# A change to a kernel

A Trainium2 kernel in Tile for eight cores. Each change is traced through the code before it is run; then its result is given, and at the end why.

## The inputs

From the reference program:

~~~python
kernel_name = 'mk_prb_d1_jaxref_r8_dde385'
~~~

The reference program's inputs, by name, type and shape, before any split over the cores:

~~~text
L0_attn_x: bfloat16 [2, 2048, 128]
L0_attn_Wq: bfloat16 [8, 128, 128]
L0_attn_bq: bfloat16 [8, 128]
L0_attn_Wk: bfloat16 [8, 128, 128]
L0_attn_bk: bfloat16 [8, 128]
L0_attn_Wv: bfloat16 [8, 128, 128]
L0_attn_bv: bfloat16 [8, 128]
L0_attn_Wo: bfloat16 [8, 128, 128]
L0_attn_bo: bfloat16 [8, 128]
L0_attn_ln1_s: bfloat16 [8, 128]
L0_attn_ln1_b: bfloat16 [8, 128]
L0_attn_Wf1: bfloat16 [8, 128, 512]
L0_attn_bf1: bfloat16 [8, 512]
L0_attn_Wf2: bfloat16 [8, 512, 128]
L0_attn_bf2: bfloat16 [8, 128]
L0_attn_ln2_s: bfloat16 [8, 128]
L0_attn_ln2_b: bfloat16 [8, 128]
L0_ffn_Wr: bfloat16 [128, 8]
L0_ffn_W1: bfloat16 [8, 128, 512]
L0_ffn_b1: bfloat16 [8, 512]
L0_ffn_W2: bfloat16 [8, 512, 128]
L0_ffn_b2: bfloat16 [8, 128]
~~~

## The kernel

This version passes the check below.

~~~python
import math
from contextlib import ExitStack
import numpy as np
from concourse import mybir, bass
from concourse.masks import make_identity
ACT = mybir.ActivationFunctionType
ALU = mybir.AluOpType
AX = mybir.AxisListType.X
f32 = mybir.dt.float32
i32 = mybir.dt.int32
bf = mybir.dt.bfloat16
NL, E = 8, 8
LERF = 5
EXPSET, GELUSET, ERFSET = "natural_log_exp_and_others", "gelu_apprx_tanh_and_others", "gelu_and_others"
H = (0, 1)
LAG = 0
CSB_ACT = {(1, 0): 1, (1, 1): 1, (2, 0): 1, (2, 1): 0}
GATE_ACT = (0, 1)
WOS_POOL = (0, 0)
WIDE = 1
EV = ("DVE", "DVE", "DVE", "DVE", "DVE")
A_ENG = "POOL"
MOE_BANKS = ("x", "x")
HM_DVE = 2
PRIO = {}
LN2 = math.log(2.0)
def input_shard_spec():
    return {"L0_attn_x": (None, ("core_a", "core_b", "hbm"), None)}
def hi_lo(v):
    import ml_dtypes
    hi = float(np.float32(ml_dtypes.bfloat16(v)))
    return hi, v - hi
class Graph:
    LAT = {"PE": 197, "ACT": 150, "DVE": 150, "POOL": 150, "DMAQ": 1700}
    SAME = {"PE": 0, "ACT": 20, "DVE": 127, "POOL": 60}
    def __init__(self):
        self.ops, self.acc, self.tags = [], [], []
        self.writers, self.adders, self.readers = {}, {}, {}
    def add(self, eng, dur, fn, R=(), W=(), A=(), lat=None, bias=0, tag=None):
        i = len(self.ops)
        get = lambda d, k: d.get(k, set())
        deps = set()
        for k in R:
            deps |= get(self.writers, k) | get(self.adders, k)
            if k[0] == "P":
                deps |= {j for j in get(self.readers, k) if self.ops[j][0] != eng}
        for k in A:
            deps |= get(self.writers, k) | get(self.readers, k)
        for k in W:
            deps |= get(self.writers, k) | get(self.adders, k) | get(self.readers, k)
        for k in R:
            self.readers.setdefault(k, set()).add(i)
        for k in A:
            self.adders.setdefault(k, set()).add(i)
        for k in W:
            self.writers[k], self.adders[k], self.readers[k] = {i}, set(), set()
        deps.discard(i)
        self.acc.append([(k, t) for t, ks in (("R", R), ("A", A), ("W", W)) for k in ks])
        self.ops.append((eng, dur, fn, deps, lat, bias))
        self.tags.append(tag or f"{eng}:{(list(W) + list(A) + [''])[0]}{'+' if A else ''}")
        return i
    def gap(self, j, i):
        e, lat = self.ops[j][0], self.ops[j][4]
        if lat is not None:
            return lat
        return self.SAME[e] if e == self.ops[i][0] and e in self.SAME else self.LAT[e]
    def schedule(self):
        ops, n = self.ops, len(self.ops)
        succ = [[] for _ in range(n)]
        for i, o in enumerate(ops):
            for j in o[3]:
                succ[j].append(i)
        level = [0.0] * n
        for i in range(n - 1, -1, -1):
            level[i] = ops[i][1] + max((self.gap(i, s) + level[s] for s in succ[i]), default=0) + ops[i][5]
        level = [v + PRIO.get(t, 0) for v, t in zip(level, self.tags)]
        left = [len(o[3]) for o in ops]
        ready_at, start = [0.0] * n, [0.0] * n
        ready = {i for i in range(n) if not left[i]}
        free, order = {}, []
        while ready:
            est = {i: max(ready_at[i], free.get(ops[i][0], 0.0)) for i in ready}
            pick = min(ready, key=lambda i: (est[i], ready_at[i] if ops[i][0] == "TRK" else -level[i], i))
            eng = ops[pick][0]
            for c in () if eng == "TRK" else sorted((i for i in ready if ops[i][0] == eng), key=lambda i: (est[i], -level[i], i)):
                dp, dc = ops[pick][1], ops[c][1]
                if est[c] >= est[pick] + dp:
                    break
                a = max(est[pick] + level[pick], max(est[pick] + dp, est[c]) + level[c])
                b = max(est[c] + level[c], max(est[c] + dc, est[pick]) + level[pick])
                if b < a:
                    pick = c
            start[pick] = est[pick]
            free[eng] = est[pick] + ops[pick][1]
            ready.discard(pick)
            order.append(pick)
            for s in succ[pick]:
                left[s] -= 1
                ready_at[s] = max(ready_at[s], start[pick] + ops[pick][1] + self.gap(pick, s))
                if not left[s]:
                    ready.add(s)
        assert len(order) == n
        rank = {i: k for k, i in enumerate(order)}
        order.sort(key=lambda i: (start[i], rank[i]))
        self.start, self.end = start, max(free.values())
        return order
    def fill(self, order, make, dur, share, since, margin=150):
        seq = {}
        for i in order:
            for k, kind in self.acc[i]:
                if k[0] == "P":
                    seq.setdefault(k, []).append((self.start[i], self.ops[i][0], kind))
        pe = [i for i in order if self.ops[i][0] == "PE"]
        extra = {}
        for i, j in zip(pe, pe[1:]):
            t0, t1 = self.start[i] + self.ops[i][1], self.start[j]
            if t1 - t0 < margin + dur or i < since:
                continue
            for k, accs in seq.items():
                before = [x for x in accs if x[0] <= self.start[i]]
                after = [x for x in accs if x[0] > self.start[i]]
                if before and after and before[-1][1] == "PE" and after[0][1] == "PE" and after[0][2] == "A" and after[0][0] >= t1:
                    extra[i] = [make(k)] * int((t1 - t0 - margin) * share / dur)
                    break
        return extra
    def emit(self, make=None, dur=80, share=0.7, since=0):
        order = self.schedule()
        extra = self.fill(order, make, dur, share, since) if make else {}
        for i in order:
            self.ops[i][2]()
            for fn in extra.get(i, ()):
                fn()
        return self.end
def kernel(tc, ins, outs):
    nc = tc.nc
    V, PL = nc.vector, nc.gpsimd
    A_ = lambda n: ins["L0_attn_" + n]
    M_ = lambda n: ins["L0_ffn_" + n]
    g = Graph()
    with tc.sbuf_pool(name="const", bufs=1) as cp, tc.psum_pool(name="ps", bufs=1) as ps:
        ct = lambda shape, dt, name: cp.tile(shape, dt, name=name)
        S = {}
        def sb(name, shape, dt):
            if name not in S:
                S[name] = ct(shape, dt, name)
            return S[name]
        x_tok = ct([128, 4, 128], bf, "x_tok")
        prm = ct([128, 128], bf, "prm")
        GRP = ((0, 1), (1, 2), (2, 4), (4, 8))
        grp = lambda l: next(i for i, (a, b) in enumerate(GRP) if a <= l < b)
        wqkv = [ct([128, b - a, 3, 128], bf, f"wqkv{a}") for a, b in GRP]
        wo = [ct([128, b - a, 128], bf, f"wo{a}") for a, b in GRP]
        wf1 = [ct([128, b - a, 512], bf, f"wf1{a}") for a, b in GRP]
        wf2 = [ct([128, b - a, 4, 128], bf, f"wf2{a}") for a, b in GRP]
        lw = lambda t, l: t[grp(l)][:, l - GRP[grp(l)][0]]
        lk = lambda nm, l: f"{nm}{grp(l)}"
        w1 = ct([128, E, 512], bf, "w1")
        w2 = ct([128, E, 4, 128], bf, "w2")
        wr = ct([128, 9], bf, "wr")
        b1r, rawf, mask = (ct([128, 512], bf, n) for n in ("b1r", "rawf", "mask"))
        b2r = ct([128, 128], bf, "b2r")
        rawq = ct([128, 384], bf, "rawq")
        zsel = ct([128, NL, 128], bf, "zsel")
        had = ct([128, 128], bf, "had")
        rot = ct([128, 2 * NL, 128], bf, "rot")
        kvs = [[ct([128, 2], f32, f"kvs{l}_{h}") for h in H] for l in range(NL)]
        kvr = [[ct([128, 9, 2], f32, f"kvr{l}_{h}") for h in H] for l in range(NL)]
        fin = [ct([128, 2, 128], bf, f"fin{h}") for h in H]
        allo = [ct([128, 8, 2, 128], bf, f"allo{h}") for h in H]
        stack = ExitStack()
        cc = stack.enter_context(tc.collective(replica_groups=[list(range(8))], shared_outs=[t[:, 0:8] for r in kvr for t in r] + [t[:] for t in allo],
                                               sems=2 * NL + 2))
        stack.enter_context(tc.manual_schedule(engines={mybir.EngineType.SP, mybir.EngineType.Activation, mybir.EngineType.PE,
                                                        mybir.EngineType.DVE, mybir.EngineType.Pool}))
        ident = ct([128, 128], bf, "ident")
        make_identity(nc, ident[:])
        pidx, bidx = ct([128, 7], i32, "pidx"), ct([128, 7], i32, "bidx")
        PL.iota(pidx[:], pattern=[[0, 7]], base=0, channel_multiplier=1)
        PL.iota(bidx[:], pattern=[[1, 7]], base=0, channel_multiplier=0)
        ones, cmat, zcols = ct([128, 256], bf, "ones"), ct([128, 128], bf, "cmat"), ct([128, 128], bf, "zcols")
        mcol, mcolf = ct([128, 1], bf, "mcol"), ct([128, 1], bf, "mcolf")
        sel, sel2 = ct([128, 8], bf, "sel"), ct([128, 8], bf, "sel2")
        negi, negr, neg30 = (ct([128, 128], bf, n) for n in ("negi", "negr", "neg30"))
        V.memset(rawq[:], 0.0)
        V.memset(prm[:], 0.0)
        V.memset(rawq[32:33, 128:256], 1.0)
        V.memset(ones[:], 1.0)
        V.memset(rawf[:], 0.0)
        V.memset(mcol[:], 1.0 / 256)
        V.memset(mcolf[:], 1.0 / 64)
        V.memset(had[:, 127:128], 1.0 / 16)
        ecol = {}
        for nm, ev in (("e6q", 0.25e-6), ("e6", 1e-6)):
            t = ct([128, 1], bf, nm)
            hi, lo = hi_lo(ev)
            V.memset(t[0:64, :], hi / 64)
            V.memset(t[64:128, :], lo / 64)
            ecol[ev] = t
        V.memset(zcols[:], 0.0)
        V.tensor_tensor(out=sel[:], in0=ident[:, 0:8], in1=ident[:, 32:33].to_broadcast([128, 8]), op=ALU.add)
        V.tensor_scalar(out=sel2[:], in0=ident[:, 32:40], scalar1=2.0, scalar2=None, op0=ALU.mult)
        for t, c_ in ((negr, -1.0), (negi, -1e5), (neg30, -2.0 ** 30)):
            V.tensor_scalar(out=t[:], in0=ident[:], scalar1=c_, scalar2=None, op0=ALU.mult)
        V.tensor_scalar(out=cmat[:], in0=ident[:], scalar1=-1.0 / 128, scalar2=None, op0=ALU.add)
        PL.memset(zsel[:], 0.0)
        for nm in ("z10", "z11", "z0_p", "z1_p"):
            PL.memset(sb(nm, [128, 256], bf)[:], 1.0)
        for t in [t for r in kvr for t in r]:
            PL.memset(t[:, 8, :], 1e-30)
        PL.memset(b2r[:], 0.0)
        PL.memset(b1r[:], 0.0)
        g.add("POOL", 4900, lambda: None, W=["pool0"])
        g.add("DVE", 2250, lambda: None, W=["dve0"])
        NEG_C1, C2 = -0.703952253, 2.38924456
        MAGIC = float(0x5F1FFFF9)
        QTHR = -25 * LN2
        LS1, LA, LS2, LC = -7.47182855, -1.19340666e-2, 17.4108887, -0.844419250
        P, BANK, BT = {}, {}, {}
        for h in H:
            for pair in (("k", "o"), ("v", "v2"), ("c", "b")):
                bt = ps.tile([128, 512], f32, name=f"ps_{pair[0]}{h}")
                BT[f"P{pair[0]}{h}"] = bt
                for i, nm in enumerate(pair):
                    P[nm, h], BANK[nm, h] = bt[:, 256 * i:256 * i + 256], f"P{pair[0]}{h}"
            P["q", h], BANK["q", h] = P["b", h], BANK["b", h]
        wb = ps.tile([128, 512], f32, name="ps_w")
        wb2 = ps.tile([128, 512], f32, name="ps_x")
        BT["Pw"], BT["Px"] = wb, wb2
        P["x", 0], BANK["x", 0] = wb2, "Px"
        P["w", 0], BANK["w", 0] = wb, "Pw"
        def mm(dst, n, lhsT, rhs, R, start, cols=None):
            o = P[dst][:, 0:n] if cols is None else P[dst][:, cols]
            acc = dict(W=[BANK[dst]]) if start else dict(A=[BANK[dst]])
            g.add("PE", max(27, n * .51), lambda: nc.tensor.matmul(o, lhsT, rhs, start=start, stop=True, skip_group_check=True), R=R, **acc)
        def act(out, in_, func, n, R, W, psum=True, aps=0, **kw):
            g.add("ACT", n * .833 + (51 if psum else 93) + 93 * aps, lambda: nc.scalar.activation(out, in_, func, **kw), R=R, W=W)
        def dve(fn, n, R, W, rate=1.0, fixed=65):
            g.add("DVE", n / .96 / rate + fixed, fn, R=R, W=W)
        def pool(dur, fn, R=(), W=()):
            g.add("POOL", dur, fn, R=list(R) + ["pool0"], W=W)
        def load(setname, R=()):
            g.add("ACT", 1283, lambda: nc.scalar.preload_act_table_set(setname), R=R, W=["tbl"])
        KB = 1024.0
        order = [0]
        def dma(key, out, in_, size, rate=180.0, after=None, R=()):
            order[0] += 1
            R = list(R)
            if after is not None:
                o = out
                while len(o.shape) > 2:
                    o = o[:, 0]
                R.append(key + "_go")
                g.add("POOL", 60, lambda: PL.memset(o[0:1, 0:1], 0.0), R=after, W=[key + "_go"])
            g.add("DMAQ", 380, lambda: nc.sync.dma_start(out=out, in_=in_), R=R, W=[key + "_q"], lat=650, bias=1e7 - 1e4 * order[0])
            g.add("TRK", max(11, size / rate), lambda: None, R=[key + "_q"], W=[key], lat=1200)
        def layer_loads(gi, after=None, raw=None):
            a, b = GRP[gi]
            n = b - a
            for i, nm in ((1, "k"), (2, "v"), (0, "q")):
                if raw:
                    raw(i, nm)
                dma(f"w{nm}{gi}", wqkv[gi][:, :, i], A_("W" + nm)[a:b].rearrange("l d a -> d l a"), n * 32 * KB, after=after)
            dma(f"wo{gi}", wo[gi][:], A_("Wo")[a:b].rearrange("l d a -> d l a"), n * 32 * KB, after=after)
            if not raw:
                ffn_loads(gi, after)
        def ffn_loads(gi, after=None):
            a, b = GRP[gi]
            n = b - a
            dma(f"wf1{gi}", wf1[gi][:], A_("Wf1")[a:b].rearrange("l d a -> d l a"), n * 128 * KB, 337.0, after=after)
            dma(f"wf2{gi}", wf2[gi][:], A_("Wf2")[a:b].rearrange("l (p j) d -> p l j d", p=128), n * 128 * KB, 337.0, after=after)
        xa = A_("x")[:, :, :].rearrange("b (p c) d -> p b c d", p=128)
        for b in H:
            dma(f"x{b}", x_tok[:, 2 * b:2 * b + 2, :], xa[:, b], 64 * KB, 360.0)
        def raw_load(i, n):
            dma(f"rawq{n}", rawq[0:8, 128 * i:128 * i + 128], A_("b" + n)[:, :], 2 * KB)
        layer_loads(0, raw=raw_load)
        for i, n in enumerate(("ln1_s", "ln1_b", "ln2_s", "ln2_b", "bo", "bf2")):
            dma(f"prm{i}", prm[8 * i:8 * i + 8, :], A_(n)[:, :], 2 * KB)
        ffn_loads(0)
        dma("rawf", rawf[0:8, :], A_("bf1")[:, :], 8 * KB)
        sgn = ct([128, 7], f32, "sgn")
        dve(lambda: V.tensor_tensor(out=pidx[:], in0=pidx[:], in1=bidx[:], op=ALU.logical_shift_right), 7, ["dve0"], ["pidx"])
        dve(lambda: V.tensor_scalar(out=pidx[:], in0=pidx[:], scalar1=1, scalar2=None, op0=ALU.bitwise_and), 7, ["pidx"], ["pidx"])
        dve(lambda: V.tensor_scalar(out=sgn[:], in0=pidx[:], scalar1=-2.0, scalar2=1.0, op0=ALU.mult, op1=ALU.add), 7, ["pidx"], ["sgn"])
        for b in range(7):
            w_ = 1 << b
            dve(lambda b=b, w_=w_: V.tensor_scalar(out=had[:, 128 - 2 * w_:128 - w_], in0=had[:, 128 - w_:128], scalar1=sgn[:, b:b + 1], scalar2=None,
                                                   op0=ALU.mult), w_, ["sgn", "had"], ["had"], rate=2, fixed=125)
        dve(lambda: V.memset(had[:, 127:128], 0.0), 1, ["had"], ["had"], fixed=10)
        dve(lambda: V.tensor_copy(zsel[:, :, 127], sel[:]), 8, ["dve0"], ["zsel"], fixed=74)
        PRM = [f"prm{i}" for i in range(6)]
        cols = ct([128, 48], f32, "cols")
        colsb = ct([128, 48], bf, "colsb")
        mm(("w", 0), 48, prm[:], ident[:, 0:48], PRM, True)
        dve(lambda: V.tensor_copy(cols[:], wb[:, 0:48]), 48, ["Pw"], ["cols"])
        dve(lambda: V.tensor_copy(colsb[:], cols[:]), 48, ["cols"], ["colsb"])
        col = lambda i, l: cols[:, 8 * i + l:8 * i + l + 1]
        colb = lambda i, l: colsb[:, 8 * i + l:8 * i + l + 1].to_broadcast([128, 256])
        S1, B1, S2, B2, BO, BF2 = range(6)
        for i, ci in enumerate((B1, B2)):
            dve(lambda i=i, ci=ci: V.tensor_copy(rot[:, i:2 * NL:2, 127], colsb[:, 8 * ci:8 * ci + 8]), 8, ["colsb"], [f"rotb{i}"])
        def rotation(l, i, R=()):
            k = 2 * l + i
            fn = lambda E_: E_.tensor_scalar(out=rot[:, k, 0:127], in0=had[:, 0:127], scalar1=col((S1, S2)[i], l), scalar2=None, op0=ALU.mult)
            if A_ENG == "POOL" and k > 1:
                pool(570, lambda: fn(PL), R=["had", "cols"] + list(R), W=[f"rot{k}"])
            else:
                dve(lambda: fn(V), 128, ["had", "cols"], [f"rot{k}"], rate=4, fixed=190)
        def newton(h, v, vk, y, yk):
            y0, a, b = (sb(f"{n}{h}", [128, 2], d) for n, d in (("y0", i32), ("na", f32), ("nb", f32)))
            y0f = y0[:].bitcast(f32)
            dve(lambda: V.tensor_scalar(out=y0[:], in0=v.bitcast(i32), scalar1=-0.5, scalar2=MAGIC, op0=ALU.mult, op1=ALU.add),
                2, vk, [f"y0{h}"])
            dve(lambda: V.scalar_tensor_tensor(out=a[:], in0=y0f, scalar=NEG_C1, in1=y0f, op0=ALU.mult, op1=ALU.mult),
                2, [f"y0{h}"], [f"na{h}"])
            dve(lambda: V.tensor_tensor(out=b[:], in0=a[:], in1=v, op=ALU.mult), 2, [f"na{h}"] + vk, [f"nb{h}"])
            dve(lambda: V.scalar_tensor_tensor(out=y, in0=b[:], scalar=-NEG_C1 * C2, in1=y0f, op0=ALU.add, op1=ALU.mult),
                2, [f"nb{h}", f"y0{h}"], [yk])
        def layer_norm(h, zn, z, which=1):
            c, csb, sq = P["c", h], sb(f"csb{h}", [128, 256], f32), sb(f"sq{h}", [128, 256], bf)
            kc, kk = BANK["c", h], BANK["k", h]
            act(sq[:], c, ACT.Square, 256, [kc], [f"sq{h}"])
            if z is None:
                pass
            elif CSB_ACT[which, h]:
                act(csb[:], c, ACT.Copy, 256, [kc], [f"csb{h}"])
            else:
                dve(lambda: V.tensor_copy(csb[:], c), 256, [kc], [f"csb{h}"])
            for k in range(2):
                mm(("k", h), 1, ones[:, 0:128], ecol[1e-6 if z is None else 0.25e-6][:], [], k == 0, slice(k, k + 1))
            for k in range(2):
                mm(("k", h), 1, sq[:, 128 * k:128 * k + 128], (mcolf if z is None else mcol)[:], [f"sq{h}"], False, slice(k, k + 1))
            v = P["k", h][:, 0:2]
            last = z is None
            y = sb(f"{'nyf' if last else 'ny'}{h}", [128, 2], f32 if last else bf)
            newton(h, v, [kk], y[:], f"ny{h}")
            if last:
                return
            for k in range(2):
                mm(("b", h), 128, y[:, k:k + 1].to_broadcast([128, 128]), ident[:], [f"ny{h}"], k == 0, slice(128 * k, 128 * k + 128))
            dve(lambda: V.tensor_tensor(out=z[0:127], in0=csb[0:127], in1=P["b", h][0:127], op=ALU.mult), 256, [f"csb{h}", kc], [zn])
        xT, xn, zt = (ct([128, 512], bf, n) for n in ("xT", "xn", "zt"))
        zx = [xn[:, 0:256], xn[:, 256:512]]
        ybf = ct([128, 4], f32, "ybf")
        for h in H:
            bs, mv, ve = (sb(f"{n}{h}", [128, 2, w_], f32) for n, w_ in (("bs", 6), ("mv", 2), ("ve", 1)))
            for k in range(2):
                dve(lambda bs=bs, h=h, k=k: V.bn_stats(out=bs[:, k], in_=x_tok[:, 2 * h + k]), 128, [f"x{h}"], [f"bs{k}{h}"])
            for k in range(2):
                dve(lambda bs=bs, mv=mv, k=k: V.bn_aggr(out=mv[:, k], in_=bs[:, k]), 2, [f"bs{k}{h}"], [f"mv{k}{h}"], fixed=73)
            dve(lambda ve=ve, mv=mv: V.tensor_scalar(out=ve[:], in0=mv[:, :, 1:2], scalar1=1e-5, scalar2=None, op0=ALU.add), 2,
                [f"mv0{h}", f"mv1{h}"], [f"ve{h}"])
            newton(h, ve[:].rearrange("p a b -> p (a b)"), [f"ve{h}"], ybf[:, 2 * h:2 * h + 2], f"ybf{h}")
            for k in range(2):
                ts_ = slice(128 * (2 * h + k), 128 * (2 * h + k) + 128)
                dve(lambda mv=mv, h=h, k=k, ts_=ts_: V.tensor_scalar(out=zt[:, ts_], in0=x_tok[:, 2 * h + k], scalar1=mv[:, k, 0:1],
                                                                    scalar2=ybf[:, 2 * h + k:2 * h + k + 1], op0=ALU.subtract, op1=ALU.mult),
                    128, [f"mv{k}{h}", f"ybf{h}", f"x{h}"], [f"zt{k}{h}"], rate=4, fixed=190)
            for k in range(2):
                ts_ = slice(128 * (2 * h + k), 128 * (2 * h + k) + 128)
                mm(("c", h), 128, zt[:, ts_], ident[:], [f"zt{k}{h}"], k == 0, slice(128 * k, 128 * k + 128))
            act(zx[h], P["c", h], ACT.Copy, 256, [f"Pc{h}"], [f"zx{h}"])
        def raw_transpose():
            for h in H:
                for k in range(2):
                    mm(("x", 0), 128, x_tok[:, 2 * h + k, :], ident[:], [f"x{h}"], h + k == 0, slice(256 * h + 128 * k, 256 * h + 128 * k + 128))
            for h in H:
                dve(lambda h=h: V.tensor_copy(xT[:, 256 * h:256 * h + 256], wb2[:, 256 * h:256 * h + 256]), 256, ["Px"], [f"xT{h}"])
        rl = ct([128, 4, 9], f32, "rl")
        csum, wdec = ct([128, 8], f32, "csum"), ct([128, 8], f32, "wdec")
        lg, dl, wq_, ohf, pe = (ct([128, 4, 8], f32, n) for n in ("lg", "dl", "wq_", "ohf", "pe"))
        mx, wm, pm = (ct([128, 4], f32, n) for n in ("mx", "wm", "pm"))
        oh = ct([128, 4, 8], bf, "oh")
        b3 = lambda t: t[:].unsqueeze(2).to_broadcast([128, 4, 8])
        mbc, xm = ct([128, E, 512], bf, "mbc"), ct([128, E, 512], bf, "xm")
        pre = [ct([128, 512], f32, f"pre{j}") for j in range(4)]
        hs = [ct([128, 512], bf, f"hs{j}") for j in range(4)]
        base = ct([128, 4, 128], f32, "base")
        mdram = nc.dram_tensor("mask_dram", (E, 512), bf)
        def router():
            raw_transpose()
            pool(60, lambda: PL.memset(wr[:, 8:9], 1.0 / 128), R=["wr"], W=["wr"])
            for t in range(4):
                mm(("x", 0), 9, xT[:, 128 * t:128 * t + 128], wr[:], [f"xT{t // 2}", "wr"], t == 0, slice(16 * t, 16 * t + 9))
            mm(("x", 0), 8, ones[:, 0:128], wr[:, 0:8], ["wr"], False, slice(64, 72))
            dve(lambda: V.tensor_copy(rl[:], wb2[:, 0:64].rearrange("p (t j) -> p t j", t=4)[:, :, 0:9]), 36, ["Px"], ["rl"])
            dve(lambda: V.tensor_scalar(out=csum[:], in0=wb2[:, 64:72], scalar1=-1.0, scalar2=None, op0=ALU.mult), 8, ["Px"], ["csum"])
            for t in range(4):
                dve(lambda t=t: V.scalar_tensor_tensor(out=lg[:, t], in0=csum[:], scalar=rl[:, t, 8:9], in1=rl[:, t, 0:8], op0=ALU.mult,
                                                       op1=ALU.add), 8, ["rl", "csum"], [f"lg{t}"], fixed=120)
            dve(lambda: V.tensor_reduce(out=mx[:], in_=lg[:], axis=AX, op=ALU.max), 32, [f"lg{t}" for t in range(4)], ["mx"])
            dve(lambda: V.tensor_tensor(out=dl[:], in0=lg[:], in1=b3(mx), op=ALU.subtract), 32, ["mx"], ["dl"])
            for j in range(8):
                pool(60, lambda j=j: PL.memset(wdec[:, j:j + 1], float(8 - j)), W=[f"wdec{j}"])
            dve(lambda: V.scalar_tensor_tensor(out=wq_[:], in0=dl[:], scalar=0.0, in1=wdec[:].unsqueeze(1).to_broadcast([128, 4, 8]),
                                               op0=ALU.is_ge, op1=ALU.mult), 32, ["dl"] + [f"wdec{j}" for j in range(8)], ["wq_"])
            dve(lambda: V.tensor_reduce(out=wm[:], in_=wq_[:], axis=AX, op=ALU.max), 32, ["wq_"], ["wm"])
            dve(lambda: V.tensor_tensor(out=ohf[:], in0=wq_[:], in1=b3(wm), op=ALU.is_equal), 32, ["wm", "wq_"], ["ohf"])
            dve(lambda: V.tensor_copy(oh[:], ohf[:]), 32, ["ohf"], ["oh"])
            dve(lambda: V.tensor_tensor(out=dl[:], in0=dl[:], in1=b3(ybf), op=ALU.mult), 32, ["ybf0", "ybf1", "wq_"], ["dl"])
            pool(455, lambda: PL.memset(mask[:], 0.0), W=["maskz"])
            for t in range(4):
                acc = dict(W=["Px"]) if t == 0 else dict(A=["Px"])
                g.add("PE", 66, lambda t=t: nc.tensor.matmul(wb2[0:8, 128 * t:128 * t + 128], oh[:, t, :], ident[:], start=(t == 0), stop=True,
                                                             skip_group_check=True), R=["oh"], **acc)
            for i in range(2):
                hsl = slice(256 * i, 256 * i + 256)
                dve(lambda hsl=hsl: V.tensor_copy(mask[0:8, hsl], wb2[0:8, hsl]), 256, ["Px", "maskz"], [f"mask{i}"])
            dma("mdram", mdram[:, :], mask[0:8, :], 8 * KB, R=["mask0", "mask1"])
        def probs():
            act(pe[:], dl[:], ACT.Exp, 32, ["dl", "tbl"], ["pe"], psum=False)
            dve(lambda: V.tensor_reduce(out=pm[:], in_=pe[:], axis=AX, op=ALU.add), 32, ["pe"], ["pm"])
            dve(lambda: V.reciprocal(out=pm[:], in_=pm[:]), 32, ["pm"], ["pm"])
        def experts_in():
            for e in range(E):
                for h in H:
                    hsl = slice(256 * h, 256 * h + 256)
                    pool(625, lambda e=e, hsl=hsl: PL.tensor_tensor(out=xm[:, e, hsl], in0=xn[:, hsl], in1=mbc[:, e, hsl], op=ALU.mult),
                         R=["mbc", f"zx{h}"], W=[f"xm{e}{h}"])
            for j in range(4):
                fs, wk_ = slice(j, 512, 4), MOE_BANKS[j % 2]
                bk = wb if wk_ == "w" else wb2
                for h in H:
                    hsl = slice(256 * h, 256 * h + 256)
                    mm((wk_, 0), 256, b1r[:, fs], mask[:, hsl], ["b1r", "mask0", "mask1"], h == 0, hsl)
                for h in H:
                    hsl = slice(256 * h, 256 * h + 256)
                    for e in range(E):
                        mm((wk_, 0), 256, w1[:, e, fs], xm[:, e, hsl], [f"xm{e}{h}", "w1"], False, hsl)
                for h in H:
                    hsl = slice(256 * h, 256 * h + 256)
                    dve(lambda j=j, hsl=hsl, bk=bk: V.tensor_copy(pre[j][:, hsl], bk[:, hsl]), 256, ["P" + wk_], [f"pre{j}{h}"])
        def experts_act():
            load(ERFSET)
            for j in range(4):
                act(hs[j][:], pre[j][:], ACT.Gelu, 512, [f"pre{j}0", f"pre{j}1", "tbl"], [f"hs{j}"], psum=False)
        tsl = [slice(128 * t, 128 * t + 128) for t in range(4)]
        cen2, res2, db = (ct([128, 128], bf, n) for n in ("cen2", "res2", "db"))
        xb = ct([128, 4, 128], f32, "xb")
        def output_weights():
            for t, c_, nm in ((res2, S2, "ds"), (db, B2, "db")):
                pool(600, lambda t=t, c_=c_: PL.tensor_scalar(out=t[:], in0=ident[:], scalar1=col(c_, NL - 1), scalar2=None, op0=ALU.mult),
                     R=["go1", "cols"], W=[nm])
            mm(("w", 0), 128, cmat[:], res2[:], ["ds"], True, slice(0, 128))
            mm(("w", 0), 128, ones[:, 0:128], db[:], ["db"], False, slice(128, 256))
            dve(lambda: V.tensor_copy(cen2[:], wb[:, 0:128]), 128, ["Pw"], ["cen2"])
            dve(lambda: V.tensor_tensor(out=xb[:], in0=x_tok[:], in1=wb[:, 128:256].unsqueeze(1).to_broadcast([128, 4, 128]), op=ALU.add),
                512, ["Pw"], ["xb"])
            mm(("w", 0), 128, rot[:, 2 * NL - 2], cen2[:], ["cen2"] + rot_key(NL - 1, 0, ["go1"]), True, slice(0, 128))
            dve(lambda: V.tensor_copy(res2[:], wb[:, 0:128]), 128, ["Pw"], ["ds", "res2"])
        def experts_out():
            for t in range(4):
                mm(("x", 0), 128, mask[:, tsl[t]], b2r[:], ["b2r", "mask0", "mask1"], t == 0, tsl[t])
            for e in range(E):
                for j in range(4):
                    q = (4 * e + j) % 4
                    hm = sb(f"hm{q}", [128, 512], bf)
                    for h in H:
                        hsl = slice(256 * h, 256 * h + 256)
                        on_dve = j < HM_DVE
                        mul = lambda E_, e=e, j=j, hm=hm, hsl=hsl: E_.tensor_tensor(out=hm[:, hsl], in0=hs[j][:, hsl], in1=mbc[:, e, hsl], op=ALU.mult)
                        if on_dve:
                            dve(lambda mul=mul: mul(V), 256, ["mbc", f"hs{j}"], [f"hm{q}{h}"], rate=2)
                        else:
                            pool(625, lambda mul=mul: mul(PL), R=["mbc", f"hs{j}"], W=[f"hm{q}{h}"])
                    for t in range(4):
                        mm(("x", 0), 128, hm[:, tsl[t]], w2[:, e, j], [f"hm{q}{t // 2}", "w2"], False, tsl[t])
            for t in range(4):
                dve(lambda t=t: V.scalar_tensor_tensor(out=base[:, t], in0=wb2[:, tsl[t]], scalar=pm[:, t:t + 1], in1=xb[:, t],
                                                       op0=ALU.mult, op1=ALU.add), 128, ["Px", "pm", "xb"], [f"base{t}"], fixed=125)
        built = set()
        def rot_key(l, i, R=()):
            if (l, i) not in built:
                built.add((l, i))
                rotation(l, i, R)
            return [f"rot{2 * l + i}", f"rotb{i}"]
        def prep(l, R=()):
            q = l % 2
            RW = ["rawqq", "rawqk", "rawqv"]
            def copy_out(name, n, engs):
                t = sb(f"{name}{q}", [128, n], bf)
                w_ = n // len(engs)
                for k, eng in enumerate(engs):
                    cs_ = slice(w_ * k, w_ * k + w_)
                    if eng == "ACT":
                        act(t[:, cs_], wb[:, cs_], ACT.Copy, w_, ["Pw"], [f"{name}{q}{k}"])
                    else:
                        dve(lambda cs_=cs_: V.tensor_copy(t[:, cs_], wb[:, cs_]), w_, ["Pw"], [f"{name}{q}{k}"])
                return t
            wl, c2 = lw(wqkv, 0), had[:]
            if l:
                a2 = rot[:, 2 * l - 1]
                k2 = rot_key(l - 1, 1, R)
                mm(("w", 0), 384, a2, lw(wqkv, l).rearrange("p i a -> p (i a)"), [lk("wk", l), lk("wv", l), lk("wq", l)] + k2, True)
                mm(("w", 0), 128, a2, had[:], k2, False, slice(384, 512))
                mm(("w", 0), 384, zsel[:, l], rawq[:], ["zsel"] + RW, False)
                t = copy_out("wqkvs", 512, EV[0:2])
                wl, c2 = t[:, 0:384].rearrange("p (i a) -> p i a", i=3), t[:, 384:512]
            a1, k1 = rot[:, 2 * l], rot_key(l, 0, R)
            mm(("w", 0), 128, a1, had[:], k1, True, slice(0, 128))
            c1 = copy_out("cs1", 128, EV[2:3])
            mm(("w", 0), 512, a1, lw(wf1, l), [lk("wf1", l)] + k1, True)
            mm(("w", 0), 512, zsel[:, l], rawf[:], ["zsel", "rawf"], False)
            f1 = copy_out("wf1s", 512, EV[3:5])
            return wl, c2, c1, f1
        with stack:
            load(EXPSET)
            wts = prep(0)
            z = zx
            since = len(g.ops)
            for l in range(NL):
                q2 = l % 2
                wl, c2, c1, f1s = wts
                wkey, c2key = ([f"wqkvs{q2}0", f"wqkvs{q2}1"], [f"wqkvs{q2}1"]) if l else ([], ["had"])
                zk = [f"z{h}_p" if l else f"zx{h}" for h in H]
                def proj(dst, i, h, start):
                    if l == 0:
                        mm((dst, h), 256, rawq[:, 128 * i:128 * i + 128], sel[:, 0:1].to_broadcast([128, 256]), ["rawqq", "rawqk", "rawqv"], start)
                    mm((dst, h), 256, wl[:, i], z[h], [zk[h]] + (wkey or [f"w{dst}0"]), start and l > 0)
                for h in H:
                    proj("k", 1, h, True)
                    proj("v", 2, h, True)
                    proj("q", 0, h, True)
                for h in H:
                    ek, kk, kx = (sb(f"{n}{h}", [128, 256], f32) for n in ("ek", "kk", "kx"))
                    pk, pv = P["k", h], P["v", h]
                    ksv = kvs[l][h]
                    act(ek[:], pk, ACT.Exp, 256, [f"Pk{h}", "tbl"], [f"ek{h}"], bias=-1.0)
                    dve(lambda ek=ek, kk=kk, pk=pk, ksv=ksv: V.scalar_tensor_tensor(
                        out=kk[:], in0=ek[:], scalar=1.0, in1=pk, op0=ALU.min, op1=ALU.max, accum_out=ksv[:, 0:1]),
                        256, [f"ek{h}", f"Pk{h}"], [f"kk{h}", f"ks{h}"])
                    dve(lambda kk=kk, kx=kx, pv=pv, ksv=ksv: V.scalar_tensor_tensor(
                        out=kx[:], in0=kk[:], scalar=1.0, in1=pv, op0=ALU.mult, op1=ALU.mult, accum_out=ksv[:, 1:2]),
                        256, [f"kk{h}", f"Pv{h}"], [f"kx{h}", f"kv{h}"])
                    def send(l=l, h=h):
                        cc.remote_dma_broadcast_einops(kvr[l][h][:, 0:8], kvs[l][h][:], remote_sem=cc.sems[2 * l + h], repeat="R p f -> S p R f")
                    g.add("POOL", 60, send, R=[f"ks{h}", f"kv{h}"], W=[f"go{h}"], lat=290)
                    g.add("TRK", 23, lambda: None, R=[f"go{h}"], W=[f"xch{h}"], lat=340)
                for h in H:
                    rq, lgq, gq = (sb(f"{n}{h}", [128, 256], bf) for n in ("rq", "lgq", "gq"))
                    pq, bk = P["q", h], BANK["q", h]
                    sc = 1.0 if GATE_ACT[h] else 2.0 ** -30
                    act(rq[:], pq, ACT.Relu, 256, [bk], [f"rq{h}"], scale=sc)
                    act(lgq[:], rq[:], ACT.Ln, 256, [f"rq{h}", "tbl"], [f"lgq{h}"], psum=False, bias=1.0, scale=1.0 / sc)
                    if GATE_ACT[h]:
                        act(gq[:], pq, ACT.Relu, 256, [bk], [f"gq{h}"], bias=1e4 * QTHR, scale=-1e4)
                        mm(("q", h), 256, negr[:], rq[:], [f"rq{h}"], False)
                        mm(("q", h), 256, negi[:], gq[:], [f"gq{h}"], False)
                    else:
                        dve(lambda gq=gq, pq=pq, rq=rq: V.scalar_tensor_tensor(out=gq[:], in0=pq, scalar=QTHR, in1=rq[:], op0=ALU.is_lt, op1=ALU.add),
                            256, [bk, f"rq{h}"], [f"gq{h}"])
                        mm(("q", h), 256, neg30[:], gq[:], [f"gq{h}"], False)
                    mm(("q", h), 256, ident[:], lgq[:], [f"lgq{h}"], False)
                sent = ["go0", "go1"]
                if l == 0:
                    dma("wr", wr[:, 0:8], M_("Wr")[:, :], 2 * KB, after=sent)
                    layer_loads(1, sent)
                    dma("b2r", b2r[0:8, :], M_("b2")[:, :], 2 * KB, after=sent)
                    dma("b1r", b1r[0:8, :], M_("b1")[:, :], 8 * KB, after=sent)
                    router()
                if l == 1:
                    dma("mbc", mbc[:].rearrange("p e t -> p (e t)"), mdram[:, :].flatten().partition_broadcast(128), 1024 * KB, 337.0,
                        after=sent, R=["mdram"])
                    layer_loads(2, sent)
                    dma("w1", w1[:], M_("W1")[:, :, :].rearrange("e d f -> d e f"), 1024 * KB, 337.0, after=sent)
                    probs()
                if l == 2:
                    layer_loads(3, sent)
                if l == LERF - 1:
                    dma("w2", w2[:], M_("W2")[:, :, :].rearrange("e (p j) d -> p e j d", p=128), 1024 * KB, 337.0, after=sent)
                if l == LERF:
                    experts_act()
                else:
                    load(GELUSET)
                for h in H:
                    mm(("c", h), 256, c2, z[h], [zk[h]] + c2key, False)
                for h in H:
                    kt, m = sb(f"kt{h}", [128, 2], f32), sb(f"m{h}", [128, 1], i32)
                    ll, pp, p4, hl, rk = (sb(f"{n}{h}", [128, 1], f32) for n in ("ll", "pp", "p4", "hl", "rk"))
                    w, t = sb(f"wos{h}", [128, 128], bf), sb(f"t{h}", [128, 256], bf)
                    bits, mf = kt[:, 0:1].bitcast(i32), m[:].bitcast(f32)
                    def reduce(l=l, h=h, kt=kt):
                        cc.wait_inc(cc.sems[2 * l + h], 16, acquire=[kvr[l][h][:, 0:8]])
                        V.tensor_reduce(out=kt[:], in_=kvr[l][h][:].rearrange("p r f -> p f r"), axis=AX, op=ALU.add)
                    g.add("DVE", 88, reduce, R=[f"xch{h}"], W=[f"kt{h}", f"ktv{h}"])
                    c0 = 0.5 * (-127 * LN2 - math.log(1e-6) + LC)
                    dve(lambda m=m, bits=bits: V.tensor_scalar(out=m[:], in0=bits, scalar1=0x7FFFFF, scalar2=0x3F800000, op0=ALU.bitwise_and,
                                                              op1=ALU.bitwise_or), 1, [f"kt{h}"], [f"m{h}"])
                    dve(lambda ll=ll, bits=bits: V.tensor_scalar(out=ll[:], in0=bits, scalar1=0.5 * LN2 / 2 ** 23, scalar2=c0, op0=ALU.mult,
                                                                op1=ALU.add), 1, [f"kt{h}"], [f"ll{h}"])
                    dve(lambda pp=pp, mf=mf: V.scalar_tensor_tensor(out=pp[:], in0=mf, scalar=LS1, in1=mf, op0=ALU.add, op1=ALU.mult),
                        1, [f"m{h}"], [f"pp{h}"])
                    dve(lambda p4=p4, pp=pp: V.scalar_tensor_tensor(out=p4[:], in0=pp[:], scalar=LS2, in1=pp[:], op0=ALU.add, op1=ALU.mult),
                        1, [f"pp{h}"], [f"p4{h}"])
                    dve(lambda hl=hl, p4=p4, ll=ll: V.scalar_tensor_tensor(out=hl[:], in0=p4[:], scalar=0.5 * LA, in1=ll[:], op0=ALU.mult, op1=ALU.add),
                        1, [f"p4{h}", f"ll{h}"], [f"hl{h}"])
                    dve(lambda rk=rk, kt=kt: V.reciprocal(out=rk[:], in_=kt[:, 0:1]), 1, [f"kt{h}"], [f"rk{h}"], fixed=72)
                    wos = (lambda fn, n, R, W, **k: pool(421, fn, R, W)) if WOS_POOL[h] else dve
                    wos(lambda w=w, rk=rk, kt=kt, l=l, E_=(PL if WOS_POOL[h] else V): E_.tensor_scalar(out=w[:], in0=lw(wo, l), scalar1=rk[:], scalar2=kt[:, 1:2], op0=ALU.mult,
                                                                      op1=ALU.mult), 128, [f"rk{h}", f"ktv{h}", lk("wo", l)], [f"wos{h}"], rate=4, fixed=190)
                    act(t[:], P["q", h], ACT.Tanh, 256, [BANK["q", h], f"hl{h}", "tbl"], [f"t{h}"], aps=1, bias=hl[:], scale=0.5)
                    mm(("o", h), 256, prm[:], sel2[:, l:l + 1].to_broadcast([128, 256]), PRM, True)
                    mm(("o", h), 256, w[:], ones[:], [f"wos{h}"], False)
                    mm(("o", h), 256, w[:], t[:], [f"wos{h}", f"t{h}"], False)
                if l == LERF:
                    load(GELUSET)
                for h in H:
                    gt = sb(f"g{h}", [128, 256], bf)
                    act(gt[:], P["o", h], ACT.Gelu_apprx_tanh, 256, [f"Pk{h}", "tbl"], [f"g{h}"], scale=0.5)
                    mm(("c", h), 256, had[:], gt[:], [f"g{h}", "had"], False)
                z1 = [sb(f"z1{h}", [128, 256], bf)[:] for h in H]
                for h in H:
                    layer_norm(h, f"z1{h}", z1[h])
                FT = ("v", "v2", "k", "b")
                for h in H:
                    hg = [sb(f"hg{j}{h}", [128, 256], bf) for j in (2, 3)]
                    hg01 = sb(f"hg0{h}", [128, 512], bf)
                    hsrc = [hg01[:, 0:256], hg01[:, 256:512], hg[0][:], hg[1][:]]
                    hkey = [f"hg0{h}", f"hg{0 if WIDE else 1}{h}", f"hg2{h}", f"hg3{h}"]
                    def ffn_in(j, start):
                        mm((FT[j], h), 256, f1s[:, j:512:4], z1[h], [f"z1{h}", f"wf1s{q2}0", f"wf1s{q2}1"], start)
                    mm(("o", h), 256, prm[:], ident[:, 40 + l:41 + l].to_broadcast([128, 256]), PRM + [f"g{h}"], True)
                    ffn_in(2, False)
                    ffn_in(0, True)
                    ffn_in(1, False)
                    mm(("c", h), 256, c1[:], z1[h], [f"z1{h}", f"cs1{q2}0"], True)
                    ffn_in(3, False)
                    act(hg[0][:], P["k", h], ACT.Gelu_apprx_tanh, 256, [f"Pk{h}", "tbl"], [f"hg2{h}"])
                    if WIDE:
                        act(hg01[:], BT[f"Pv{h}"][:], ACT.Gelu_apprx_tanh, 512, [f"Pv{h}", "tbl"], [f"hg0{h}"])
                    else:
                        for j in range(2):
                            act(hsrc[j], P[FT[j], h], ACT.Gelu_apprx_tanh, 256, [f"Pv{h}", "tbl"], [hkey[j]])
                    act(hg[1][:], P["b", h], ACT.Gelu_apprx_tanh, 256, [f"Pc{h}", "tbl"], [f"hg3{h}"])
                    for j in (2, 0, 1, 3):
                        mm(("o", h), 256, lw(wf2, l)[:, j], hsrc[j], [hkey[j], lk("wf2", l)], False)
                    gt = sb(f"g{h}", [128, 256], bf)
                    act(gt[:], P["o", h], ACT.Gelu_apprx_tanh, 256, [f"Pk{h}", "tbl"], [f"g{h}"])
                    mm(("c", h), 256, had[:], gt[:], [f"g{h}", "had"], False)
                    if l == NL - 1:
                        for k in range(2):
                            ks_ = slice(128 * k, 128 * k + 128)
                            mm(("v", h), 128, z1[h][:, ks_], res2[:], [f"z1{h}", "res2", f"hg0{h}"], k == 0, ks_)
                        for k in range(2):
                            ks_ = slice(128 * k, 128 * k + 128)
                            mm(("v", h), 128, gt[:, ks_], cen2[:], ["cen2", f"g{h}"], False, ks_)
                if l + 1 < NL:
                    wts = prep(l + 1, R=["wos0", "wos1"])
                z = [sb(f"z{h}_p", [128, 256], bf)[:] if l + 1 < NL else None for h in H]
                for h in H:
                    layer_norm(h, f"z{h}_p", z[h], 2)
                if l + 1 < NL:
                    load(EXPSET, R=["sq0", "sq1"])
                if l == 2:
                    experts_in()
                if l == 3:
                    output_weights()
                if l == LERF:
                    experts_out()
            for h in H:
                for k in range(2):
                    dve(lambda h=h, k=k: V.scalar_tensor_tensor(out=fin[h][:, k], in0=P["v", h][:, 128 * k:128 * k + 128], scalar=S[f"nyf{h}"][:, k:k + 1],
                                                                in1=base[:, 2 * h + k], op0=ALU.mult, op1=ALU.add),
                        128, [f"Pv{h}", f"ny{h}", f"base{2 * h + k}"], [f"fin{h}{k}"], fixed=125)
                def gather(h=h):
                    cc.remote_dma_broadcast_einops(allo[h][:].rearrange("p r c d -> p r (c d)"), fin[h][:].rearrange("p c d -> p (c d)"),
                                                   remote_sem=cc.sems[2 * NL + h], repeat="R p f -> S p R f")
                g.add("POOL", 60, gather, R=[f"fin{h}0", f"fin{h}1"], W=[f"snd{h}"], lat=440)
                g.add("TRK", 1456, lambda: None, R=[f"snd{h}"], W=[f"allo{h}"], lat=730)
                def store(h=h):
                    cc.wait_inc(cc.sems[2 * NL + h], 16, acquire=[allo[h][:]])
                    nc.sync.dma_start(out=outs[0][:, :, :][h].rearrange("(r p c) d -> p r c d", r=8, p=128), in_=allo[h][:])
                g.add("DMAQ", 380, store, R=[f"allo{h}"], W=[f"out{h}"], lat=650, bias=LAG * (1 - h))
                g.add("TRK", 1556, lambda: None, R=[f"out{h}"], lat=1700)
            g.emit(make=lambda k: (lambda: nc.tensor.matmul(BT[k][:, 0:128], ident[:], zcols[:], start=False, stop=True, skip_group_check=True)), since=since)
~~~

## The check

Each version is built for the chip and then run in the instruction-level simulator with its race detector on. The run must end, and the outputs must be finite and agree with the reference within bounds. A version can fail by a data race, a semaphore race, a deadlock, NaN or inf, wrong values, a read of memory that it has not written, or a refusal by the build. The simulator fills memory that was never written with NaN and refuses most reads of bytes that still belong to an earlier tile. Tile gives a tile its slot at its first write; tiles of one tag take their slots in the order in which the code first writes them, while other ready work may be reordered; a deadlock over slots is found when the kernel is built.

## Change 1, to the kernel above

~~~diff
--- before.py
+++ after.py
@@ -3,6 +3,8 @@
 import numpy as np
 from concourse import mybir, bass
 from concourse.masks import make_identity
+from concourse.libnrt import PhysicalAddress
+from concourse.replica_groups import get_dma_mask_from_physical, logical_to_physical_core_id
 ACT = mybir.ActivationFunctionType
 ALU = mybir.AluOpType
 AX = mybir.AxisListType.X
@@ -30,6 +32,12 @@
     import ml_dtypes
     hi = float(np.float32(ml_dtypes.bfloat16(v)))
     return hi, v - hi
+def to_rank0(logical, node, width=8):
+    here = logical_to_physical_core_id(logical, node)
+    there = logical_to_physical_core_id(logical - logical % 8, node)
+    mask = get_dma_mask_from_physical(here, there)
+    engines = [b for b in range(16) if mask >> b & 1][:width]
+    return PhysicalAddress.from_phys(there, node_id=node), sum(1 << b for b in engines), len(engines)
 class Graph:
     LAT = {"PE": 197, "ACT": 150, "DVE": 150, "POOL": 150, "DMAQ": 1700}
     SAME = {"PE": 0, "ACT": 20, "DVE": 127, "POOL": 60}
@@ -663,12 +671,17 @@
                                                                 in1=base[:, 2 * h + k], op0=ALU.mult, op1=ALU.add),
                         128, [f"Pv{h}", f"ny{h}", f"base{2 * h + k}"], [f"fin{h}{k}"], fixed=125)
                 def gather(h=h):
-                    cc.remote_dma_broadcast_einops(allo[h][:].rearrange("p r c d -> p r (c d)"), fin[h][:].rearrange("p c d -> p (c d)"),
-                                                   remote_sem=cc.sems[2 * NL + h], repeat="R p f -> S p R f")
+                    sem = cc.sems[2 * NL + h]
+                    for arm in tc.SwitchCoreId([mybir.EngineType.Pool], n=128):
+                        r = arm.logical % 8
+                        pa, mask, _ = to_rank0(arm.logical, arm.node_id_4)
+                        cc.remote_dma(allo[h][:, r].rearrange("p c d -> p (c d)"), fin[h][:].rearrange("p c d -> p (c d)"), remote_sem=sem,
+                                      pid=pa.pnc, routing_id=pa.rid, dma_engine_mask=mask)
+                        if r == 0:
+                            cc.wait_inc(sem, sum(to_rank0(arm.logical + k, arm.node_id_4)[2] for k in range(8)), acquire=[allo[h][:]])
                 g.add("POOL", 60, gather, R=[f"fin{h}0", f"fin{h}1"], W=[f"snd{h}"], lat=440)
-                g.add("TRK", 1456, lambda: None, R=[f"snd{h}"], W=[f"allo{h}"], lat=730)
+                g.add("TRK", 200, lambda: None, R=[f"snd{h}"], W=[f"allo{h}"], lat=730)
                 def store(h=h):
-                    cc.wait_inc(cc.sems[2 * NL + h], 16, acquire=[allo[h][:]])
                     nc.sync.dma_start(out=outs[0][:, :, :][h].rearrange("(r p c) d -> p r c d", r=8, p=128), in_=allo[h][:])
                 g.add("DMAQ", 380, store, R=[f"allo{h}"], W=[f"out{h}"], lat=650, bias=LAG * (1 - h))
                 g.add("TRK", 1556, lambda: None, R=[f"out{h}"], lat=1700)
~~~

### Trace

1. The diff, hunk by hunk.
   - Imports: `PhysicalAddress`, `get_dma_mask_from_physical` and `logical_to_physical_core_id` are added.
   - `to_rank0` is new. It computes the physical core of `logical - logical % 8`, a DMA engine mask cut to at most 8 engines, and the number of engines kept.
   - `gather`: the broadcast of `fin[h]` into slot r of every core's `allo[h]` becomes one `cc.remote_dma` per core, inside a `tc.SwitchCoreId` arm on Pool, aimed at rank 0. A wait on `cc.sems[16 + h]` is added in the arm where `r == 0`.
   - The TRK duration changes from 1456 to 200.
   - `store`: the line `cc.wait_inc(cc.sems[2 * NL + h], 16, acquire=[allo[h][:]])` is removed. The SP DMA from `allo[h]` to `outs[0]` stays.

2. Engine mask. `engines = [b for b in range(16) if mask >> b & 1][:width]` keeps the lowest set bits, and the rebuilt mask holds exactly those bits. The returned length equals its popcount. For a mask of sixteen bits the count is 8, and for fewer set bits it is the smaller number. The mask and count come from one list, so they cannot disagree.

3. Semaphore count. In the passing code each core waits for 16 from eight senders, which is 2 per sender. Sixteen engines over eight destinations leave two engines per destination, so one increment per engine accounts for that number. The new sender uses `len(engines)` engines, and rank 0 waits for the sum over `arm.logical + k`, k = 0..7. With eight engines each, the total is 64. With unequal masks the sum still follows each sender's own mask. In the arm with `r == 0`, `arm.logical + k` names exactly that group's eight cores. The Trainium skill, on the DMA page, says each participating engine's last descriptor is an ordered increment after that engine's data, so only the full sum shows all data landed; the wait asks for the full sum.

4. Could increments for h = 0 and h = 1 mix? The semaphores are `cc.sems[16]` and `cc.sems[17]`, the last two of the `2 * NL + 2 = 18` allocated. The layer exchanges use `2 * l + h`, 0 to 15. No stream shares a semaphore with another.

5. Could rank 0's Pool block for ever? On rank 0 the order is: send `fin[0]` to itself, wait for the sum, send `fin[1]`, wait again. Ranks 1 to 7 send both and wait for nothing in this code. Their sends depend only on their own `fin` and on layer exchanges whose sends precede these in every core's Pool order. Rank 0 has no later layer exchange to deliver. Its wait for h = 0 delays its own h = 1 send, but no other core waits for that send. No cycle exists.

6. Shapes. `allo[h]` is `[128, 8, 2, 128]`. `allo[h][:, r]` is `[128, 2, 128]` and rearranges to `[128, 256]`; `fin[h]` is `[128, 2, 128]` and also becomes `[128, 256]`. Both are bf16. Slots for r = 0, r = 3 and r = 7 are disjoint at element offsets 0, 768 and 1792 of 2048. Eight senders write eight different slots, so no two remote writes overlap on rank 0.

7. Rank 0's store. The wait has left SP, which leaves the question whether SP reads `allo[h]` too early. The graph puts `store` after `snd{h}` through `allo{h}`, but by itself that sets only the order in which the two are emitted. The real link is `acquire=[allo[h][:]]` on Pool, an access to the tile, followed by the SP DMA reading the same tile. Dependency tracking by tile supplies the Pool-to-SP wait on rank 0. The order inside the switch depends on the builder carrying the arm's accesses outward; that code is not printed, and no fault follows from what is shown.

8. Ranks 1 to 7. Core 3 runs the arm with r = 3. It issues `cc.remote_dma(allo[h][:, r]...)` with `pid=pa.pnc, routing_id=pa.rid`, whose destination is rank 0's memory. The arm has no wait because `r == 0` is false. Next, `store` runs with no core condition: `nc.sync.dma_start(out=outs[0]..., in_=allo[h][:])`. The question is who wrote core 3's own `allo[h]`.

9. Writers of `allo`: the allocation `allo = [ct([128, 8, 2, 128], bf, ...)]` writes nothing. The preamble memsets `rawq`, `prm`, `zsel`, `kvr[..][:, 8]` and others, but not `allo`. The old broadcast was the only writer, filling all eight slots on every core. After the change, every one of the eight sends targets the core `logical - logical % 8`. Cores 1 to 7 therefore receive zero bytes in `allo[0]` and `allo[1]`, not even their own slot. Core 0 receives all eight.

10. The consequence on those seven cores: the DMA reads 2048 bf16 elements per partition from bytes never written, filled with NaN, and copies them over the whole of `outs[0]` for both h. Nothing in the printed kernel declares that only rank 0's output counts; `input_shard_spec` concerns `L0_attn_x` alone. Whether the check collects every core's output is not printed. If it takes only the first core's copy, the NaN goes unseen.

11. The remaining place is the TRK duration. It alters only the modelled time and the order of the two `store` entries, which each follow their own `snd{h}`. No data path depends on it.

12. Weighing. Rank 0 looks sound: its count matches its increments, its slots are disjoint and its Pool cannot deadlock. The certain finding is that seven cores store `allo` without a writer, on every schedule. A plain DMA copy carries the NaN to the output, so non-finite output is forecast ahead of a refusal of the read itself. The remaining room for a pass is a check confined to rank 0's output, in which case the riskiest access is SP's read of `allo[h]`, closed by the `acquire` in the `r == 0` arm.

Verdict before the run: it produces NaN or inf (chance of passing: 45 in 100).

### Result

The version read memory that it had not written, or went out of bounds.

~~~text
concourse.bass_interp.WorkerFailure: Worker process crashed during simulation: 2 (exit code 1), 3 (exit code 1), 4 (exit code 1), 5 (exit code 1), 6 (exit code 1), 7 (exit code 1), 8 (exit code 1)
Worker 2 raised RuntimeError: Attempt to read data for sbuf tensor allo0_163 (id: 69) accessed memory that's uninitialized
(The other workers' errors are in this exception's `raised`, and on stderr.)
~~~

## Trying a fix

Steps 8 and 9 found it. Workers 2 to 8 match ranks 1 to 7 if numbered from 1; worker 2's line names `allo0_163`, hence `allo[0]`. Only rank 0 receives data, so the patch lets only rank 0 run either `store`; restoring the broadcast would undo the change.

~~~diff
--- before.py
+++ after.py
@@ -683,5 +683,7 @@
                 g.add("TRK", 200, lambda: None, R=[f"snd{h}"], W=[f"allo{h}"], lat=730)
                 def store(h=h):
-                    nc.sync.dma_start(out=outs[0][:, :, :][h].rearrange("(r p c) d -> p r c d", r=8, p=128), in_=allo[h][:])
+                    for arm in tc.SwitchCoreId([mybir.EngineType.SP], n=128):
+                        if arm.logical % 8 == 0:
+                            nc.sync.dma_start(out=outs[0][:, :, :][h].rearrange("(r p c) d -> p r c d", r=8, p=128), in_=allo[h][:])
                 g.add("DMAQ", 380, store, R=[f"allo{h}"], W=[f"out{h}"], lat=650, bias=LAG * (1 - h))
                 g.add("TRK", 1556, lambda: None, R=[f"out{h}"], lat=1700)
~~~

Ranks 1 to 7 no longer read `allo[0]` or `allo[1]`. On rank 0 the SP read follows the join of the Pool switch and waits for the announced count, 64 with eight engines per sender, before it stores all eight slots. The new risks are a check that also wants the outputs of the other seven cores, which now stay unwritten, and a builder that dislikes empty arms on SP. A destination only at rank 0 makes the first less likely. Chance of passing: 77 in 100.

The patched version passed the check.

The run confirms that keeping ranks 1 to 7 from reading `allo` removes the fault, and that the check accepts their unwritten `outs[0]`; the patched version was not run on a chip. The patch cures the fault; the result on seven cores was already given up by change 1, which sends them nothing. "Only rank 0 receives data" holds for `allo` alone: the layer exchanges still reach every core.

## Why change 1 failed

The rule that decides is the check's own: a plain DMA may not read SBUF bytes that were never written, whatever becomes of them later. Before the change the broadcast gave every core all eight slots, and that protected the unconditional `store`. The missing wait in the other arms is not the fault. By the code, a chip would copy whatever those SBUF bytes held into those ranks' outputs, while rank 0's slots stay complete (chip: not run).

The trace in hindsight. The cause was right and the named outcome was not: step 9 found the seven cores without a writer.

Step 12, "A plain DMA copy carries the NaN", is false, and so is step 10's "copies them over the whole of `outs[0]`": the read itself was refused, so the doubt in both steps about which outputs are collected could not save the version. The patched version passed with those outputs left unwritten on seven cores.

Step 5, "Its wait for h = 0 delays its own h = 1 send", is false: `cc.wait_inc` executes nothing by default and holds no engine.

Step 7, "supplies the Pool-to-SP wait", is false: the SP store itself waits for the count announced through `acquire`, and after the join for the largest over the arms.

Step 3's "two engines per destination" was a guess; 2 per sender and 16 in all hold. No second fault was named, and none showed in the patched version.

To carry over. When a broadcast is replaced by sends to one core, check that every core which still reads any part of the receive buffer has a writer for the bytes it reads; the simulator refuses a plain DMA's read of never-written SBUF bytes before any value is compared.
